# A change to a kernel

A Trainium2 kernel in raw Bass for eight cores. Each change is traced through the code before it is run; then its result is given, and at the end why.

## The inputs

From the reference program:

~~~python
kernel_name = 'mk_sandwich_d1_jaxref_1024_b5df21'
~~~

The reference program's inputs, by name, type and shape, before any split over the cores:

~~~text
L0_attn_x: float32 [4, 4096, 1024]
L0_attn_w_qkv: float32 [3072, 1024]
L0_attn_b_qkv: float32 [3072]
L0_attn_w_out: float32 [1024, 1024]
L0_attn_b_out: float32 [1024]
L0_attn_omega: float32 [2, 16, 64, 32]
L0_attn_quad_nodes: float32 [2]
L0_attn_quad_weights: float32 [2]
L0_ffn_rail_maker: float32 [4, 64, 16, 16]
L0_ffn_rail_up_proj: float32 [4, 64, 64, 16]
L0_ffn_w_cproj: float32 [1024, 16384]
~~~

## The kernel

This version passes the check below. Parts that the changes do not touch are left out, as marked.

~~~python
import numpy as np
from collections import Counter
from contextlib import ExitStack
import concourse.bass as bass
import concourse.mybir as mybir
from concourse.bass_utils import run_bass_kernel_spmd
F32 = mybir.dt.float32
BF16 = mybir.dt.bfloat16
AF = mybir.ActivationFunctionType
ALU = mybir.AluOpType
AP = bass.AP
B, T, DM = 4, 4096, 1024
NOWN = 2048
DB = 8
# ... lines 15 to 20 left out
NB, NC = 16, 8
NT = 16
NG = 16
STR = [(g, tb) for tb in range(4) for g in range(2)] + [(g, tb) for g in range(2, NG) for tb in range(4)]
# ... lines 25 to 38 stand in the diff
HEADS = ((0, 6), (6, 12), (12, 16))
def p_order(b):
# ... lines 41 to 50 left out
    own, inner, z_in = NC <= b < NB, a >= NC, z >= NC
# ... lines 52 to 102 left out
    own, inner = NC <= b < NB, a >= NC
# ... lines 104 to 120 left out
P_USE = [u for b in range(-1, NB + 1) for u in p_order(b)]
# ... lines 122 to 127 stand in the diff
    return 4 * b + j + 1
def nk_count(b, h):
    return 2 * b + h + 1 if b < NC else NC + b + 1
def build_nc():
# ... lines 132 to 139 left out
    bvo_row = dram_in("bvo_row", (1, 2 * DM))
# ... lines 141 to 157 left out
    with es:
        def sb(n, shp, dt):
            return es.enter_context(nc.sbuf_tensor(n, list(shp), dt))
# ... lines 161 to 164 left out
        sel2_bf = sb("sel2_bf", (128, 2), BF16)
# ... lines 166 to 173 stand in the diff
        cscale_sb = sb("cscale_sb", (128, 1), F32)
# ... lines 175 to 182 left out
        st2 = sb("st2", (128, 12), F32)
# ... lines 184 to 200 left out
        S = {s: es.enter_context(nc.semaphore("sem_" + s)) for s in SEMS}
        with nc.psum_tensor("psS", [128, 512], F32) as psS, \
             nc.psum_tensor("psX", [128, 1024], F32) as psX, \
             nc.psum_tensor("psF0", [128, 512], F32) as psF0, \
             nc.psum_tensor("psF1", [128, 512], F32) as psF1, \
             nc.psum_tensor("psP0", [128, 512], F32) as psP0, \
             nc.psum_tensor("psP1", [128, 512], F32) as psP1, \
             nc.psum_tensor("psP2", [128, 512], F32) as psP2:
            psF, psP = [psF0, psF1], [psP0, psP1, psP2]
        with nc.psum_tensor("ps_below", [128, 5 * 512], F32), \
             nc.psum_tensor("psPt0", [128, 1024], BF16) as psPt0, \
             nc.psum_tensor("psPt1", [128, 1024], BF16) as psPt1, \
             nc.psum_tensor("psPt2", [128, 1024], BF16) as psPt2:
            psPt = [psPt0, psPt1, psPt2]
# ... lines 215 to 217 left out
        def sba(n, shp, dt):
            return es_attn.enter_context(nc.sbuf_tensor(n, list(shp), dt))
        wk_bf = sba("wk_bf", (128, DB * 1024), BF16)
        wv_bf = sba("wv_bf", (128, DB * 1024), BF16)
        wq_bf = sba("wq_bf", (128, DB * 1024), BF16)
# ... lines 223 to 228 stand in the diff
        va = [sba("va0", (128, 2 * 1056), BF16), sba("va1", (128, 2 * 1056), BF16)]
        kT = [sba("kT0", (128, 2048), BF16), sba("kT1", (128, 2048), BF16)]
        pk = sba("pk", (128, 1024), F32)
        eK = sba("eK", (128, 1024), BF16)
        sK = sba("sK", (128, 1024), BF16)
# ... lines 234 to 244 left out
        kf = sbo("kf", (128, 2048), BF16)
        ctx = [sbo("ctx0", (128, DM), BF16), sbo("ctx1", (128, DM), BF16)]
        ctxT = [sbo("ctxT0", (128, DM), BF16), sbo("ctxT1", (128, DM), BF16)]
        Am = sbo("Am", (128, 2 * 1024), BF16)
        ao = [sbo("ao0", (128, 512), F32), sbo("ao1", (128, 512), F32)]
# ... lines 250 to 258 stand in the diff
        l3 = [sb("l3_%d" % i, (128, 4 * 1024), BF16) for i in range(2)]
# ... lines 260 to 264 left out
        def tensor_program(t):
            n = Counter()
            heldP, heldF = {}, {}
            def p_bank(use, freed, count):
                assert P_USE[n["P"]] == use
                n["P"] += 1
                k = P_BANK[use]
                if k in heldP:
                    t.wait_ge(S[heldP[k][0]], heldP[k][1])
                heldP[k] = (freed, count)
                return k
            def f_bank(use, freed, count):
# ... lines 277 to 281 left out
                heldF[k] = (freed, count)
                return psF[k]
            def turn(bank, src):
                for db in range(DB):
                    m = t.transpose(psPt[bank][:, db * 128:(db + 1) * 128],
# ... lines 287 to 302 stand in the diff
                bank = p_bank(("TL", 0, k), "a_tl", k + 1)
                t.wait_ge(S["v_lt"], k + 1)
                turn(bank, lnt[k % 2]).then_inc(S["p_tl"], 1)
            def proj(k, w, b, i, jj):
                for db in range(DB):
                    c = db * 1024 + (2 * i + jj) * 128
                    m = t.matmul(psP[k][:, jj * 256:(jj + 1) * 256], w[:, c:c + 128],
                                 AP(xT[b % 2], db * 128, [[2048, 128], [1024, 2], [1, 128]]),
                                 start=(db == 0), stop=(db == DB - 1))
                return m
            def proj_k(b, i, jj):
# ... lines 314 to 323 stand in the diff
                        t.wait_ge(S["dwk1"], 16)
                m = proj(P_BANK["K", b, i], wk_bf, b, i, jj)
                if jj:
                    m.then_inc(S["p_k"], 1)
            def proj_q(b, i, jj):
                if jj == 0:
                    p_bank(("Q", b, i), "a_zq", 4 * (b - NC) + i + 1)
                    if b == NC and i == 0:
                        t.wait_ge(S["dwq"], 16)
                m = proj(P_BANK["Q", b, i], wq_bf, b, i, jj)
                if jj:
                    m.then_inc(S["p_q"], 1)
# ... lines 336 to 355 stand in the diff
                for hf in halves:
                    for tt in range(2):
                        for q in range(4):
                            sc, c = (4 * hf + q) * 256 + tt * 128, 16 * hf + 8 * tt + 2 * q
                            m = t.matmul(ps[:, c:c + 2], sq[:, sc:sc + 128], sel2_bf[:, :],
                                         start=True, stop=True)
                m.then_inc(S["p_nk"], 1)
            def om_k(b, u):
                h, tt = u // 2, u % 2
                ps = f_bank(("MK", b, u), "v_znk", 4 * b + u + 1)
# ... lines 366 to 372 left out
            def norm_q(b):
                ps = f_bank(("NQ", b, 0), "v_nq", b - NC + 1)
                t.wait_ge(S["a_sqq"], 2 * (b - NC) + 2)
# ... lines 376 to 387 left out
            def spread_q(a, i):
                ps = f_bank(("BQ", a, i), "v_znq", 4 * (a - NC) + i + 1)
                t.wait_ge(S["a_rnq"], a - NC + 1)
                spread(ps, rnQ, i).then_inc(S["p_bq"], 1)
# ... lines 392 to 398 left out
            def om_q(a, i):
                ps = f_bank(("MQ", a, i), "a_fq", 4 * (a - NC) + i + 1)
                t.wait_ge(S["v_znq"], 4 * (a - NC) + i + 1)
# ... lines 402 to 408 stand in the diff
                    for hh in range(2):
                        kw = {} if hh == 0 else {"tile_position": (0, 64)}
                        kc = c * 1024 + p * 128 + hh * 64
                        vc = c * 1056 + (2 * p + hh) * 66
# ... lines 413 to 416 left out
                m.then_inc(S["p_S"], 1)
            def key_sums(a, c, chunks):
                n["ks"] += 1
                ps = f_bank(("KS", a, c), "v_ks", n["ks"])
# ... lines 421 to 426 left out
                m.then_inc(S["p_ks"], 1)
            def scores(a, c, h):
                k = 4 * (a - NC) + 2 * c + h
# ... lines 430 to 436 stand in the diff
                    for hh in range(2):
                        kw = {} if hh == 0 else {"tile_position": (64, 0)}
                        m = t.matmul(psX[:, hh * 512 + pp * 128:hh * 512 + pp * 128 + 128],
                                     kf[hh * 64:hh * 64 + 64, k0:k0 + 128],
                                     qf[hh * 64:hh * 64 + 64, s0:s0 + 128],
                                     start=True, stop=True, **kw)
                m.then_inc(S["p_x"], 1)
            def context(a, c, g):
                u = 6 * (a - NC) + 3 * c + g
                ps = psP[p_bank(("C", a, 3 * c + g), "v_ctx", u + 1)]
                t.wait_ge(S["v_A"], 4 * (a - NC) + 2 * c + (1 if g == 0 else 2))
                t.wait_ge(S["a_S"], 1 + 2 * (a - NC) + c)
                t.wait_ge(S["v_ks"], NC + 2 * (a - NC) + c)
                h0, h1 = HEADS[g]
                for p in range(h0 // 2, h1 // 2):
# ... lines 452 to 454 left out
                    for e in range(2):
                        ca = (p // 4) * 1024 + e * 512 + (p % 4) * 128
                        vc = c * 1056 + (2 * p + e) * 66
                        m = t.matmul(ps[:, o + 65 * e:o + 65 * e + 65], Am[:, ca:ca + 128],
                                     va[a % 2][:, vc:vc + 65], start=False, stop=(e == 1))
                m.then_inc(S["p_c"], 1)
# ... lines 461 to 478 stand in the diff
                else:
                    t.wait_ge(S["drt"], 32)
# ... lines 481 to 490 left out
            t.wait_ge(S["deye"], 16)
# ... lines 492 to 497 left out
            t.wait_ge(S["dcst"], 16 * 2)
# ... lines 499 to 571 left out
            for b in range(NC, NB):
                a, z = b - 1, b - 2
                inner, z_in = a >= NC, z >= NC
# ... lines 575 to 725 left out
            def late_tl(k):
                t.wait_ge(S["a_ge"], n["ra"])
                t.wait_ge(S["v_lt"], k + 1)
                turn(0, lnt[k % 2]).then_inc(S["p_tl"], 1)
                n["tl"] = k + 1
            def c_proj(T):
# ... lines 732 to 737 left out
                for cc in range(8):
                    if tt == 0 and cc % 4 == 0:
                        t.wait_ge(S["a_ge"], 2 * st + cc // 4 + 1)
                    for oh in range(2):
                        c = (T % 2) * 1024 + oh * 512
                        m = t.matmul(psB[:, c:c + 512],
                                     hb[st % 3][:, cc * 512 + tt * 128:cc * 512 + tt * 128 + 128],
# ... lines 745 to 754 stand in the diff
            n["tl"] = NA
# ... lines 756 to 763 left out
        def vector_program(v):
            def stats(dst, src, slot):
                v.bn_stats(st6[:, 12 * slot:12 * slot + 6], src[:, 0:512])
                v.bn_stats(st6[:, 12 * slot + 6:12 * slot + 12], src[:, 512:1024])
                v.drain()
                return v.bn_aggr(dst, st6[:, 12 * slot:12 * slot + 12])
            def ln1_stats(b, tt):
                v.wait_ge(S["dxl%d" % tt], 16 * (b + 1))
                stats(mv1[:, 2 * tt:2 * tt + 2], xl[tt], tt).then_inc(S["v_st1"], 1)
            def ln1_apply(b, tt):
                v.wait_ge(S["a_rs1"], b + 1)
                if b:
                    v.wait_ge(S["p_tx"], 2 * (b - 1) + tt + 1)
                v.tensor_scalar(lnx[tt][:, :], xl[tt][:, :], mv1[:, 2 * tt:2 * tt + 1],
                                rs1[:, 2 + tt:3 + tt], op0=ALU.subtract,
                                op1=ALU.mult).then_inc(S["v_lnx"], 1)
            def tx(b, tt):
                v.wait_ge(S["p_tx"], 2 * b + tt + 1)
                if b >= 2:
# ... lines 783 to 799 stand in the diff
                v.tensor_scalar(nrmK[:, c], psF[F_BANK["NK", b, h]][:, c],
                                1e-24, NSCALE, op0=ALU.max, op1=ALU.mult).then_inc(S["v_nk"], 1)
            def norm_q(b):
                v.wait_ge(S["p_nq"], b - NC + 1)
                v.tensor_scalar(nrmQ[:, :], psF[F_BANK["NQ", b, 0]][:, 0:256], 1e-24, NSCALE,
                                op0=ALU.max, op1=ALU.mult).then_inc(S["v_nq"], 1)
# ... lines 806 to 816 left out
            def zn_q(a, i):
                u = 4 * (a - NC) + i
                v.wait_ge(S["p_bq"], u + 1)
# ... lines 820 to 823 left out
            def feat_k(b, h):
                v.wait_ge(S["a_fk"], 2 * b + h + 1)
                if h == 0 and b >= 2:
                    v.wait_ge(S["p_S"], 2 * (b - 1))
                    v.wait_ge(S["p_ks"], b - 1 if b - 2 < NC else NC + 2 * (b - 1 - NC))
                v.tensor_scalar(eK[:, :], eK[:, :], E20, EM20, op0=ALU.min, op1=ALU.max)
                v.drain()
                v.tensor_tensor(AP(kT[b % 2], h * 512, [[2048, 128], [1024, 2], [1, 512]]),
                                AP(sK, 0, [[1024, 128], [512, 2], [1, 512]]),
                                AP(eK, 0, [[1024, 128], [512, 2], [1, 512]]),
                                op=ALU.mult).then_inc(S["v_fk"], 1)
            def feat_q(a, i):
                v.wait_ge(S["a_fq"], 4 * (a - NC) + i + 1)
                if a > NC and i == 0:
                    v.wait_ge(S["p_c"], 6 * (a - NC))
                e = eQ[:, (i % 2) * 512:(i % 2) * 512 + 512]
                s = sQ[:, (i % 2) * 512:(i % 2) * 512 + 512]
                v.tensor_scalar(e, e, E20, EM20, op0=ALU.min, op1=ALU.max)
                v.drain()
                v.tensor_tensor(qf[:, i * 512:i * 512 + 512], s, e,
                                op=ALU.mult).then_inc(S["v_fq"], 1)
# ... lines 845 to 851 left out
            def mask(a, c, h):
                k = 4 * (a - NC) + 2 * c + h
                v.wait_ge(S["p_x"], k + 1)
                if k >= 2:
                    v.wait_ge(S["p_c"], 6 * (a - NC) + 3 * (c - 1) + (2 if h == 0 else 3))
                v.tensor_tensor(AP(Am, h * 1024, [[2048, 128], [128, 8], [1, 128]]),
                                AP(psX, 0, [[1024, 128], [128, 8], [1, 128]]),
                                AP(tri_bf, 0, [[128, 128], [0, 8], [1, 128]]),
                                op=ALU.mult).then_inc(S["v_A"], 1)
            def context(a, c, g):
# ... lines 862 to 864 left out
                ps = psP[P_BANK["C", a, 3 * c + g]]
                v.wait_ge(S["p_c"], u + 1)
                if a > NC and g == 0:
                    v.wait_ge(S["p_tc"], 2 * (a - 1 - NC) + c + 1)
                v.tensor_scalar(dnm[:, 0:nh], AP(ps, 64, [[512, 128], [65, nh]]), 1e-6, None, op0=ALU.max)
                v.drain()
                v.reciprocal(dnm[:, 6:6 + nh], dnm[:, 0:nh])
                v.drain()
                v.tensor_tensor(AP(ctx[c], h0 * 64, [[DM, 128], [64, nh], [1, 64]]),
# ... lines 874 to 886 stand in the diff
            def out_resid(k):
                r = k % 2
                v.wait_ge(S["a_r2"], k + 1)
                v.wait_ge(S["dai%d" % r], 16 * (k // 2 + 1))
                v.wait_ge(S["dxt%d" % r], 16 * (k // 2 + 1))
                v.scalar_tensor_tensor(xt[r][:, :], ai[r][:, :], rs2[:, NT + k:NT + k + 1], xt[r][:, :],
                                       op0=ALU.mult, op1=ALU.add).then_inc(S["v_x1"], 1)
                v.tensor_tensor(cm2[:, k:k + 1], mv2[:, 2 * k:2 * k + 1], rs2[:, NT + k:NT + k + 1],
                                op=ALU.mult)
            def out_stats(k):
                v.drain()
                stats(mv3[:, 2 * (k % 2):2 * (k % 2) + 2], xt[k % 2], k % 2).then_inc(S["v_s3"], 1)
            def out_norm(k):
                tt = k % 2
                v.wait_ge(S["a_r3"], k + 1)
                if k >= 2:
                    v.wait_ge(S["p_tl"], k - 1)
                v.tensor_scalar(lnt[tt][:, :], xt[k % 2][:, :], mv3[:, 2 * tt:2 * tt + 1],
                                rs3[:, 2 + tt:3 + tt], op0=ALU.subtract,
                                op1=ALU.mult).then_inc(S["v_lt"], 1)
# ... lines 907 to 911 left out
                                op=ALU.mult).then_inc(S["v_rb"], 1)
# ... lines 913 to 919 stand in the diff
            ln1_stats(0, 1)
            ln1_apply(0, 0)
            ln1_apply(0, 1)
            tx(0, 0)
# ... lines 924 to 926 left out
            v.wait_ge(S["din"], 16 * 3)
            v.tensor_scalar(small_f[:, 0:3], qnw_sb[:, 0:3], 0.0, None, op0=ALU.max)
            v.drain()
            v.tensor_scalar(small_f[:, 3:6], small_f[:, 0:3], 2.0, 1e-18, op0=ALU.mult,
                            op1=ALU.max)
# ... lines 932 to 941 stand in the diff
            v.tensor_scalar(svecs[:, 6:9], small_f[:, 0:3], INV_SQRT32, None, op0=ALU.mult)
            v.drain()
            v.tensor_scalar(svecs[:, 9:12], svecs[:, 6:9], cscale_sb[:, 0:1], None,
                            op0=ALU.mult).then_inc(S["v_cst"], 1)
# ... lines 946 to 963 left out
# ... lines 964 to 975 stand in the diff
# ... lines 976 to 978 left out
# ... lines 979 to 993 stand in the diff
                a, z = b - 1, b - 2
                inner, nxt, z_in = a >= NC, b + 1 < NB, z >= NC
# ... lines 996 to 1008 stand in the diff
                    feat_q(a, 0)
                    zn_q(a, 2)
# ... lines 1011 to 1035 stand in the diff
                    mask(a, 1, 0)
# ... lines 1037 to 1046 left out
                if inner:
# ... lines 1048 to 1055 stand in the diff
                if inner:
# ... lines 1057 to 1083 stand in the diff
            mask(a, 1, 0)
            context(a, 0, 1)
# ... lines 1086 to 1101 stand in the diff
                r = tile % 4
# ... lines 1103 to 1105 left out
                v.tensor_tensor(oacc[:, c + h0:c + h1], oacc[:, c + h0:c + h1], x1t[r][:, h0:h1],
                                op=ALU.add).then_inc(S["v_fin"], 1)
            def last_bias(tile):
                r = tile % 4
                v.wait_ge(S["a_rf"], tile + 1)
                v.scalar_tensor_tensor(rsf[:, 8 + r:9 + r], smf[:, 4 + r:5 + r], rsf[:, 4 + r:5 + r],
                                       cm2[:, tile:tile + 1], op0=ALU.mult,
                                       op1=ALU.subtract).then_inc(S["v_nmf"], 1)
# ... lines 1114 to 1154 left out
        def scalar_program(a_):
            a = a_
            def rstd(ready, count, var, tmp, out, done, eps=EPS):
                a.wait_ge(S[ready], count)
                a.activation(tmp, var, AF.Ln, bias=EPS)
                a.drain()
                a.activation(out, tmp, AF.Exp, scale=-0.5).then_inc(S[done], 1)
            def ln1_rstd(b):
                rstd("v_st1", 2 * b + 2, AP(mv1, 1, [[4, 128], [2, 2]]), rs1[:, 0:2], rs1[:, 2:4], "a_rs1")
            def evict(z, ps, i, col):
                for jj in range(2):
                    c = i * 512 + jj * 256
                    m = a.activation(z[:, c:c + 256], ps[:, jj * 256:jj * 256 + 256], AF.Identity,
                                     bias=bqkv_sb[:, col + 2 * i + jj:col + 1 + 2 * i + jj])
# ... lines 1169 to 1177 stand in the diff
                    a.wait_ge(S["p_mk"], 4 * (b - 1) + 2 * (i // 2) + 2)
                evict(zK, psP[P_BANK["K", b, i]], i, 8).then_inc(S["a_zk"], 1)
            def evict_q(b, i):
                a.wait_ge(S["p_q"], 4 * (b - NC) + i + 1)
                if b > NC:
                    a.wait_ge(S["v_znq"], 4 * (b - NC - 1) + i + 1)
                evict(zQ, psP[P_BANK["Q", b, i]], i, 0).then_inc(S["a_zq"], 1)
            def square_k(b, j):
                a.drain()
                if b > NC:
                    a.wait_ge(S["p_nq"], b - NC)
# ... lines 1189 to 1192 left out
            def square_q(b, j):
                a.drain()
# ... lines 1195 to 1204 left out
            def inv_q(b):
# ... lines 1206 to 1208 left out
                a.activation(rnQ[:, :], nrmQ[:, :], AF.Exp, scale=-0.5,
                             bias=cst_b[:, 2:3]).then_inc(S["a_rnq"], 1)
            def feat_k(b, h):
                a.wait_ge(S["v_znk"], 4 * b + 2 * h + 2)
                if b or h:
                    a.wait_ge(S["v_fk"], 2 * b + h)
                w = 9 if b < NC else 6
                for r in range(2):
                    e, q, x = (AP(y, 32 * r, [[1024, 128], [64, 16], [1, 32]]) for y in (eK, sK, pk))
                    a.activation(e, x, AF.Exp, bias=svecs[:, 4 + r:5 + r], scale=svecs[:, 1 + r:2 + r])
                    m = a.activation(q, x, AF.Square, scale=svecs[:, w + 1 + r:w + 2 + r])
                m.then_inc(S["a_fk"], 1)
            def feat_q(q, i):
                u = 4 * (q - NC) + i
                r = slice((i % 2) * 512, (i % 2) * 512 + 512)
                a.wait_ge(S["p_mq"], u + 1)
                if u >= 2:
                    a.wait_ge(S["v_fq"], u - 1)
                ps = psF[F_BANK["MQ", q, i]]
# ... lines 1228 to 1252 stand in the diff
            def rstd3(k):
                tt = k % 2
                rstd("v_s3", k + 1, mv3[:, 2 * tt + 1:2 * tt + 2], rs3[:, tt:tt + 1],
                     rs3[:, 2 + tt:3 + tt], "a_r3")
            def rstd3_two(k):
                a.wait_ge(S["v_s3"], k + 2)
                a.activation(rs3[:, 0:2], AP(mv3, 1, [[4, 128], [2, 2]]), AF.Ln, bias=EPS)
                a.drain()
                a.activation(rs3[:, 2:4], rs3[:, 0:2], AF.Exp, scale=-0.5).then_inc(S["a_r3"], 2)
            def tl(k):
                a.wait_ge(S["p_tl"], k + 1)
                if k < 4:
                    if k:
                        a.wait_ge(S["dl3"], 16 * k)
                    a.copy(stg[:, :], psPt[P_BANK["TL", 0, k]][:, :]).then_inc(S["a_tl"], 1)
                else:
                    bank = P_BANK["TL", 0, k] if k < NA else 0
                    if k == 4:
                        a.wait_ge(S["p_v"], 4 * NB)
                    a.copy(l3[k // 4][:, (k % 4) * 1024:(k % 4) * 1024 + 1024],
                           psPt[bank][:, :]).then_inc(S["a_tl"], 1)
# ... lines 1274 to 1280 left out
                             AF.Gelu).then_inc(S["a_ge"], 1)
# ... lines 1282 to 1289 stand in the diff
            square_k(0, 0)
            a.wait_ge(S["v_sv"], 1)
            a.activation(small_f[:, 9:12], small_f[:, 3:6], AF.Ln)
            a.drain()
            a.activation(svecs[:, 0:3], small_f[:, 9:12], AF.Exp, scale=0.5)
            a.activation(small_f[:, 3:6], small_f[:, 6:9], AF.Ln)
            a.drain()
            a.activation(small_f[:, 0:3], small_f[:, 3:6], AF.Exp,
                         scale=0.25).then_inc(S["a_sv"], 1)
# ... lines 1299 to 1302 left out
            a.wait_ge(S["v_cst"], 1)
# ... lines 1304 to 1309 left out
            feat_k(0, 1)
            evict_k(1, 3)
# ... lines 1312 to 1328 stand in the diff
                square_k(b, 0)
                ln1_rstd(b + 1)
                evict_k(b, 2)
# ... lines 1332 to 1374 stand in the diff
                    tl(k - 1)
                feat_k(b, 1)
# ... lines 1377 to 1382 left out
                square_q(b, 0)
# ... lines 1384 to 1389 stand in the diff
                square_q(b, 1)
# ... lines 1391 to 1418 stand in the diff
            def last_rstd(tile):
# ... lines 1420 to 1423 left out
                a.drain()
                a.activation(rsf[:, r:r + 1], smf[:, 8 + r:9 + r], AF.Ln, bias=EPS, scale=1.0 / DM)
                a.drain()
# ... lines 1427 to 1450 left out
        def sync_program(s):
            for tt in range(2):
                s.dma_start(xl[tt][:, :], tok(x_carry, tt)).then_inc(S["dxl%d" % tt], 16)
            for sbuf, dr in ((qnw_sb, qnw_col), (bqkv_sb, bqkv_c), (cscale_sb, cscale)):
                s.dma_start(sbuf[:, :], dr[:, :]).then_inc(S["din"], 16)
            def x_load(b, tt):
                if b:
                    s.wait_ge(S["v_lnx"], 2 * (b - 1) + tt + 1)
                src = tok(x_carry, 2 * b + tt) if b < NC else tok(x_own, 2 * (b - NC) + tt)
# ... lines 1460 to 1473 stand in the diff
                    spill(b - 2, 3)
# ... lines 1475 to 1483 left out
            s.wait_ge(S["p_v"], 4 * NB)
# ... lines 1485 to 1488 left out
            s.wait_ge(S["v_lt"], NT)
# ... lines 1490 to 1506 left out
        def gpsimd_program(g):
# ... lines 1508 to 1510 left out
            g.dma_start(eye_bf[:, :], c_eye[:, :]).then_inc(S["deye"], 16)
# ... lines 1512 to 1515 left out
            for sbuf, dr in ((sel2_bf, c_sel2), (omega_bf, omega_bd)):
                g.dma_start(sbuf[:, :], dr[:, :]).then_inc(S["dcst"], 16)
            for j in range(2):
                g.dma_start(AP(wv_bf, j * 512, [[DB * 1024, 128], [1024, 8], [1, 512]]),
                            AP(wqkvT, 2048 + j * 512, [[3072, 128], [128 * 3072, 8], [1, 512]])
                            ).then_inc(S["dwv%d" % j], 16)
# ... lines 1522 to 1528 stand in the diff
            g.dma_start(dst, src).then_inc(S["dwq"], 16)
            g.dma_start(AP(wout_bf, 0, [[DB * 1024, 128], [1024, 8], [1, 1024]]),
                        AP(woutT, 0, [[1024, 128], [128 * 1024, 8], [1, 1024]])
                        ).then_inc(S["dwo"], 16)
# ... lines 1533 to 1536 left out
            def tile_in(k):
                r = k % 2
                if k >= 2:
                    g.wait_ge(S["v_x1"], k - 1)
# ... lines 1541 to 1543 left out
                if k >= 2:
                    g.wait_ge(S["dx1%d" % r], 16 * (k // 2))
                    g.wait_ge(S["v_lt"], k - 1)
# ... lines 1547 to 1588 left out
def stage_inputs(L0_attn_x, L0_attn_w_qkv, L0_attn_b_qkv, L0_attn_w_out,
# ... lines 1590 to 1596 left out
    bvo_row = np.ascontiguousarray(np.concatenate(
# ... lines 1598 to 1664 left out
~~~

## The check

Each version is built for the chip and then run in the instruction-level simulator with its race detector on. The run must end, and the outputs must be finite and agree with the reference within bounds. A version can fail by a data race, a semaphore race, a deadlock, NaN or inf, wrong values, a read of memory that it has not written, or a refusal by the build. The simulator fills memory that was never written with NaN and refuses most reads of bytes that still belong to an earlier tile. The race detector takes semaphore waits and drains, with what follows from them, as order. Queue order serves between TensorE's matmuls and transposes, except in the row-tile case below; on another engine it does not order a compute instruction's write after an earlier compute instruction's read, whatever the distance. It also counts as data races, when nothing orders them, two engines on one PSUM bank and 32-partition quadrant, reads included; two matmuls from different row tiles of one tiling mode into one bank and quadrant; and two Pool instructions in which different Q7 cores both read or both write the same 16 partitions, the cores being counted from each operand's start partition. A wait on an engine's compute instruction covers its earlier compute instructions. Most reads of SBUF or PSUM bytes last written under another tensor's name are refused, padding included.

## Change 1, to the kernel above

~~~diff
--- before.py
+++ after.py
@@ -25,14 +25,14 @@
 NSTR = len(STR)
 NA = 6
 SEMS = (
-    "din", "deye", "dcst", "dcs2", "dwk0", "dwk1", "dwv0", "dwv1", "dwq", "dwo", "drt", "dbf", "dlo",
+    "din", "deye", "dcst", "dcs2", "dwk0", "dwk1", "dwv0", "dwv1", "dwq", "dwo", "drt", "dbf",
     "dxl0", "dxl1", "dao0", "dao1", "dai0", "dai1", "dxt0", "dxt1", "dx10", "dx11", "dl3",
     "dwc0", "dwc1", "dlt", "dxr0", "dxr1", "dxr2", "dxr3", "dout",
-    "v_sv", "a_sv", "v_ini", "a_hi", "v_lo", "v_cst", "v_st1", "a_rs1", "v_lnx", "p_tx", "v_tx", "a_tx",
+    "v_sv", "a_sv", "v_ini", "v_cst", "v_st1", "a_rs1", "v_lnx", "p_tx", "v_tx", "a_tx",
     "p_k", "a_zk", "a_sqk", "p_nk", "v_nk", "a_rnk", "p_mk", "v_znk", "a_fk", "v_fk",
-    "p_tk", "v_tk", "p_q", "a_zq", "a_sqq", "p_nq", "v_nq", "a_rnq", "p_bq", "v_znq", "p_mq",
-    "a_fq", "v_fq", "p_v", "a_v", "p_S", "a_S", "p_ks", "v_ks", "p_x", "v_A", "p_c", "v_ctx",
-    "p_tc", "v_tc", "p_o", "a_o", "v_sh", "v_s2", "a_r2", "v_x1", "v_s3", "a_r3", "v_lt",
+    "p_tk", "a_tk", "p_q", "a_zq", "a_sqq", "p_nq", "v_nq", "a_rnq", "p_bq", "v_znq", "p_mq",
+    "a_fq", "v_fq", "p_v", "v_v", "p_S", "a_S", "p_ks", "v_ks", "p_x", "v_A", "p_c", "v_ctx",
+    "p_tc", "a_tc", "p_o", "v_o", "v_s2", "a_r2", "v_x1", "v_s3", "a_r3", "v_lt",
     "p_tl", "a_tl", "p_rb", "v_rb", "p_ra", "a_ge", "p_cp", "v_oa", "v_sm", "a_rf", "v_nmf",
     "a_ap", "v_fin",
 )
@@ -122,6 +122,12 @@
 F_USE = [u for b in range(NB + 1) for u in f_order(b)]
 P_BANK = {u: i % 3 for i, u in enumerate(P_USE)}
 F_BANK = {u: i % 2 for i, u in enumerate(F_USE)}
+def tx_done(b, tt):
+    if b < 2:
+        return "v_tx", 2 * b + tt + 1
+    if b <= NC:
+        return ("v_tx", b + 3) if tt == 0 else ("a_tx", b - 1)
+    return "a_tx", NC - 1 + 2 * (b - NC - 1) + tt + 1
 def v_count(b, j):
     if b < 2:
         return 4 * (j // 2) + 2 * b + j % 2 + 1
@@ -166,8 +172,6 @@
         eye_bf = sb("eye_bf", (128, 128), BF16)
         tri_bf = sb("tri_bf", (128, 128), BF16)
         diagmask_bf = sb("diagmask_bf", (128, 128), BF16)
-        biasrows = sb("biasrows", (2, 2 * DM), BF16)
-        ones2 = sb("ones2", (2, 128), BF16)
         onec = sb("onec", (128, 1), BF16)
         bqkv_sb = sb("bqkv_sb", (128, 16), F32)
         svecs = sb("svecs", (128, 12), F32)
@@ -223,6 +227,7 @@
         wout_bf = sba("wout_bf", (128, DB * 1024), BF16)
         xl = [sba("xl0", (128, DM), F32), sba("xl1", (128, DM), F32)]
         lnx = [sba("lnx0", (128, DM), BF16), sba("lnx1", (128, DM), BF16)]
+        bvo = sba("bvo", (128, 2 * DM), F32)
         xT = [sba("xT0", (128, 2048), BF16), sba("xT1", (128, 2048), BF16)]
         zK = sba("zK", (128, 2048), BF16)
         sq = sba("sq", (128, 2048), BF16)
@@ -250,9 +255,6 @@
         stg = sbo("stg", (128, DM), BF16)
         es_own.close()
         with nc.sbuf_tensor("rut_bf", [16, 16384], BF16) as rut_bf:
-            pass
-        with nc.sbuf_tensor("bvo_f", [1, 2 * DM], F32) as bvo_f, \
-             nc.sbuf_tensor("bvo_lo", [1, 2 * DM], BF16) as bvo_lo:
             pass
         es_attn.close()
         wc0 = sb("wc0", (128, 8 * 1024), BF16)
@@ -287,16 +289,15 @@
                                     src[:, db * 128:(db + 1) * 128], eye_bf[:, :])
                 return m
             def tx(b, tt):
-                freed = ("v_tx", 2 * b + tt + 1) if b <= NC else ("a_tx", 2 * (b - NC - 1) + tt + 1)
-                k = p_bank(("TX", b, tt), *freed)
+                k = p_bank(("TX", b, tt), *tx_done(b, tt))
                 t.wait_ge(S["v_lnx"], 2 * b + tt + 1)
                 turn(k, lnx[tt]).then_inc(S["p_tx"], 1)
             def tk(a, c):
-                k = p_bank(("TK", a, c), "v_tk", 2 * (a - NC) + c + 1)
+                k = p_bank(("TK", a, c), "a_tk", 2 * (a - NC) + c + 1)
                 t.wait_ge(S["v_fk"], 2 * a + 2)
                 turn(k, kT[a % 2][:, c * 1024:c * 1024 + 1024]).then_inc(S["p_tk"], 1)
             def tc(a, c):
-                k = p_bank(("TC", a, c), "v_tc", 2 * (a - NC) + c + 1)
+                k = p_bank(("TC", a, c), "a_tc", 2 * (a - NC) + c + 1)
                 t.wait_ge(S["v_ctx"], 6 * (a - NC) + 3 * c + 3)
                 turn(k, ctx[c]).then_inc(S["p_tc"], 1)
             def tl(k):
@@ -314,10 +315,9 @@
                 if jj == 0:
                     p_bank(("K", b, i), "a_zk", 4 * b + i + 1)
                     if i == 0:
-                        if b <= NC:
-                            t.wait_ge(S["v_tx"], 2 * b + 2)
-                        else:
-                            t.wait_ge(S["a_tx"], 2 * (b - NC))
+                        for tt in range(2):
+                            done, count = tx_done(b, tt)
+                            t.wait_ge(S[done], count)
                     if b == 0 and i == 0:
                         t.wait_ge(S["dwk0"], 16)
                     if b == 0 and i == 2:
@@ -336,20 +336,16 @@
             def proj_v(b, j, part):
                 oh, tt = j // 2, j % 2
                 if part == 0:
-                    p_bank(("V", b, j), "a_v", v_count(b, j))
+                    p_bank(("V", b, j), "v_v", v_count(b, j))
                     if b == 0 and tt == 0:
                         t.wait_ge(S["dwv%d" % oh], 16)
-                    if b == 0 and j == 0:
-                        t.wait_ge(S["a_hi"], 1)
-                        t.wait_ge(S["dlo"], 16)
                 ps = psP[P_BANK["V", b, j]]
                 for db in range(4 * part, 4 * part + 4):
-                    t.matmul(ps[:, :], xT[b % 2][:, tt * 1024 + db * 128:tt * 1024 + db * 128 + 128],
-                             wv_bf[:, db * 1024 + oh * 512:db * 1024 + oh * 512 + 512],
-                             start=(db == 0), stop=False)
+                    m = t.matmul(ps[:, :], xT[b % 2][:, tt * 1024 + db * 128:tt * 1024 + db * 128 + 128],
+                                 wv_bf[:, db * 1024 + oh * 512:db * 1024 + oh * 512 + 512],
+                                 start=(db == 0), stop=(db == 7))
                 if part:
-                    t.matmul(ps[:, :], ones2[:, :], biasrows[:, oh * 512:oh * 512 + 512],
-                             start=False, stop=True).then_inc(S["p_v"], 1)
+                    m.then_inc(S["p_v"], 1)
             def norm_k(b, h, halves):
                 ps = f_bank(("NK", b, h), "v_nk", nk_count(b, h))
                 t.wait_ge(S["a_sqk"], 2 * b + halves[-1] + 1)
@@ -402,7 +398,7 @@
                 om(ps, znQ, i).then_inc(S["p_mq"], 1)
             def state(a, c):
                 t.wait_ge(S["v_fk"], 2 * a + 2)
-                t.wait_ge(S["a_v"], v_count(a, 3))
+                t.wait_ge(S["v_v"], v_count(a, 3))
                 if a >= NC:
                     t.wait_ge(S["a_S"], 1 + 2 * (a - NC) + c)
                 for p in range(8):
@@ -430,7 +426,7 @@
                 if k:
                     t.wait_ge(S["v_A"], k)
                 t.wait_ge(S["v_fq"], 4 * (a - NC) + 2 * h + 2)
-                t.wait_ge(S["v_tk"], 2 * (a - NC) + c + 1)
+                t.wait_ge(S["a_tk"], 2 * (a - NC) + c + 1)
                 for pp in range(4):
                     s0 = (4 * h + pp) * 256 + c * 128
                     k0 = c * 1024 + (4 * h + pp) * 128
@@ -461,18 +457,17 @@
             def outp(a, j, part):
                 tt, oh = j // 2, j % 2
                 if part == 0:
-                    p_bank(("O", a, j), "a_o", 4 * (a - NC) + j + 1)
-                    t.wait_ge(S["v_tc"], 2 * (a - NC) + tt + 1)
+                    p_bank(("O", a, j), "v_o", 4 * (a - NC) + j + 1)
+                    t.wait_ge(S["a_tc"], 2 * (a - NC) + tt + 1)
                     if a == NC and j == 0:
                         t.wait_ge(S["dwo"], 16)
                 ps = psP[P_BANK["O", a, j]]
                 for db in range(4 * part, 4 * part + 4):
-                    t.matmul(ps[:, :], ctxT[tt][:, db * 128:db * 128 + 128],
-                             wout_bf[:, db * 1024 + oh * 512:db * 1024 + oh * 512 + 512],
-                             start=(db == 0), stop=False)
+                    m = t.matmul(ps[:, :], ctxT[tt][:, db * 128:db * 128 + 128],
+                                 wout_bf[:, db * 1024 + oh * 512:db * 1024 + oh * 512 + 512],
+                                 start=(db == 0), stop=(db == 7))
                 if part:
-                    t.matmul(ps[:, :], ones2[:, :], biasrows[:, 1024 + oh * 512:1536 + oh * 512],
-                             start=False, stop=True).then_inc(S["p_o"], 1)
+                    m.then_inc(S["p_o"], 1)
             def rails_build(r):
                 if r:
                     t.wait_ge(S["v_rb"], r)
@@ -745,10 +740,10 @@
                                      wcb[grp % 2][:, cc * 1024 + oh * 512:cc * 1024 + oh * 512 + 512],
                                      start=(cc == 0), stop=(cc == 7))
                 m.then_inc(S["p_cp"], 1)
-            t.wait_ge(S["a_o"], 4 * NC)
+            t.wait_ge(S["v_o"], 4 * NC)
             t.wait_ge(S["v_A"], 4 * NC)
             t.wait_ge(S["v_ctx"], 6 * NC)
-            t.wait_ge(S["v_tc"], 2 * NC)
+            t.wait_ge(S["a_tc"], 2 * NC)
             t.wait_ge(S["v_ks"], NC + 2 * NC - 1)
             t.wait_ge(S["a_fq"], 4 * NC)
             t.wait_ge(S["a_S"], 1 + 2 * NC - 1)
@@ -783,17 +778,15 @@
                     v.wait_ge(S["p_v"], v_count(b - 2, 3))
                 v.tensor_copy(xT[b % 2][:, tt * 1024:tt * 1024 + 1024],
                               psPt[P_BANK["TX", b, tt]][:, :]).then_inc(S["v_tx"], 1)
-            def tk(a, c):
-                v.wait_ge(S["p_tk"], 2 * (a - NC) + c + 1)
-                if a > NC:
-                    v.wait_ge(S["p_x"], 4 * (a - NC))
-                v.tensor_copy(kf[:, c * 1024:c * 1024 + 1024],
-                              psPt[P_BANK["TK", a, c]][:, :]).then_inc(S["v_tk"], 1)
-            def tc(a, c):
-                v.wait_ge(S["p_tc"], 2 * (a - NC) + c + 1)
-                if a > NC:
-                    v.wait_ge(S["p_o"], 4 * (a - 1 - NC) + 2 * c + 2)
-                v.tensor_copy(ctxT[c][:, :], psPt[P_BANK["TC", a, c]][:, :]).then_inc(S["v_tc"], 1)
+            def evict_v(b, j):
+                oh, tt = j // 2, j % 2
+                v.wait_ge(S["p_v"], v_count(b, j))
+                if b == 0 and j == 0:
+                    v.wait_ge(S["dbf"], 16)
+                v.tensor_tensor(AP(va[b % 2], tt * 1056 + oh * 528, [[2 * 1056, 128], [66, 8], [1, 64]]),
+                                AP(psP[P_BANK["V", b, j]], 0, [[512, 128], [64, 8], [1, 64]]),
+                                AP(bvo, oh * 512, [[2 * DM, 128], [64, 8], [1, 64]]),
+                                op=ALU.add).then_inc(S["v_v"], 1)
             def norm_k(b, h, halves):
                 c = slice(16 * halves[0], 16 * halves[-1] + 16)
                 v.wait_ge(S["p_nk"], nk_count(b, h))
@@ -874,13 +867,17 @@
                                 AP(ps, 0, [[512, 128], [65, nh], [1, 64]]),
                                 AP(dnm, 6, [[12, 128], [1, nh], [0, 64]]),
                                 op=ALU.mult).then_inc(S["v_ctx"], 1)
-            def o_stats(a, j):
+            def out_half(a, j):
                 hh, oh = 4 * (a - NC) + j, j % 2
                 k = hh // 2
-                v.wait_ge(S["a_o"], hh + 1)
-                if oh == 0 and k:
-                    v.drain()
-                v.bn_stats(st2[:, 6 * oh:6 * oh + 6], ao[oh][:, :]).then_inc(S["v_sh"], 1)
+                v.wait_ge(S["p_o"], hh + 1)
+                if hh >= 2:
+                    v.wait_ge(S["dao%d" % oh], 16 * k)
+                v.tensor_tensor(ao[oh][:, :], psP[P_BANK["O", a, j]][:, :],
+                                bvo[:, DM + oh * 512:DM + oh * 512 + 512],
+                                op=ALU.add).then_inc(S["v_o"], 1)
+                v.drain()
+                v.bn_stats(st2[:, 6 * oh:6 * oh + 6], ao[oh][:, :])
                 if oh:
                     v.drain()
                     v.bn_aggr(mv2[:, 2 * k:2 * k + 2], st2[:, 0:12]).then_inc(S["v_s2"], 1)
@@ -913,7 +910,6 @@
             v.memset(small_f[:, 0:12], 1.0)
             v.memset(cst_b[:, 0:1], EPS)
             v.memset(cst_b[:, 2:3], LN_NS_HALF)
-            v.memset(ones2[:, :], 1.0)
             v.memset(onec[:, :], 1.0)
             v.memset(kc_run[:, :], 0.0).then_inc(S["v_ini"], 1)
             ln1_stats(0, 0)
@@ -932,10 +928,6 @@
             v.tensor_scalar(svecs[:, 3:6], qnw_sb[:, 0:3], -1.0, None, op0=ALU.mult)
             v.tensor_scalar(small_f[:, 6:9], qnw_sb[:, 3:6], 0.0, 1e-18, op0=ALU.max,
                             op1=ALU.max).then_inc(S["v_sv"], 1)
-            v.wait_ge(S["dbf"], 16)
-            v.wait_ge(S["a_hi"], 1)
-            v.tensor_tensor(bvo_lo[:, :], bvo_f[:, :], biasrows[0:1, :],
-                            op=ALU.subtract).then_inc(S["v_lo"], 1)
             ln1_apply(1, 0)
             ln1_apply(1, 1)
             v.wait_ge(S["a_sv"], 1)
@@ -964,12 +956,19 @@
             norm_k(1, 1, (1,))
             ln1_apply(2, 0)
             ln1_apply(2, 1)
+            evict_v(0, 0)
+            evict_v(0, 1)
+            evict_v(1, 0)
             feat_k(1, 0)
             zn_k(1, 2)
+            evict_v(1, 1)
             zn_k(1, 3)
+            evict_v(0, 2)
+            evict_v(0, 3)
             tx(2, 0)
-            tx(2, 1)
+            evict_v(1, 2)
             feat_k(1, 1)
+            evict_v(1, 3)
             key_sums(0, 0, 1)
             for b in range(2, NC):
                 a = b - 1
@@ -979,15 +978,18 @@
                 zn_k(b, 0)
                 zn_k(b, 1)
                 ln1_apply(b + 1, 0)
+                evict_v(b, 0)
                 ln1_apply(b + 1, 1)
                 if 2 <= b < 6:
                     rails_build(b - 2)
+                evict_v(b, 1)
                 norm_k(b, 1, (1,))
+                feat_k(b, 0)
                 tx(b + 1, 0)
-                feat_k(b, 0)
+                evict_v(b, 2)
                 zn_k(b, 2)
                 zn_k(b, 3)
-                tx(b + 1, 1)
+                evict_v(b, 3)
                 key_sums(a, 0, b)
                 feat_k(b, 1)
             for b in range(NC, NB):
@@ -996,13 +998,8 @@
                 ks = NC + 2 * (a - NC)
                 k = b - NC - 2
                 if inner:
-                    tk(a, 0)
                     zn_q(a, 0)
                     zn_q(a, 1)
-                if z_in:
-                    tc(z, 1)
-                if inner:
-                    tk(a, 1)
                 if k >= 1:
                     out_norm(k - 1)
                 if inner:
@@ -1011,25 +1008,30 @@
                     feat_q(a, 1)
                     zn_q(a, 3)
                 if z_in:
-                    o_stats(z, 2)
+                    out_half(z, 2)
                 if nxt:
                     ln1_stats(b + 1, 0)
                 if inner:
                     feat_q(a, 2)
                 if z_in:
-                    o_stats(z, 3)
+                    out_half(z, 3)
                 norm_k(b, 0, (0, 1))
                 if inner:
+                    feat_q(a, 3)
+                evict_v(b, 0)
+                if inner:
                     mask(a, 0, 0)
-                    feat_q(a, 3)
                 zn_k(b, 0)
+                evict_v(b, 1)
                 zn_k(b, 1)
                 if inner:
                     mask(a, 0, 1)
+                evict_v(b, 2)
                 if nxt:
                     ln1_stats(b + 1, 1)
                 feat_k(b, 0)
                 zn_k(b, 2)
+                evict_v(b, 3)
                 zn_k(b, 3)
                 if inner:
                     context(a, 0, 0)
@@ -1048,8 +1050,6 @@
                     mask(a, 1, 1)
                 if nxt:
                     ln1_apply(b + 1, 1)
-                if inner:
-                    tc(a, 0)
                 feat_k(b, 1)
                 if k >= 0:
                     out_stats(k)
@@ -1057,27 +1057,24 @@
                     context(a, 1, 0)
                     context(a, 1, 1)
                     context(a, 1, 2)
-                    o_stats(a, 0)
+                    out_half(a, 0)
                     key_sums(a, 1, ks + 2)
                 norm_q(b)
                 if inner:
-                    o_stats(a, 1)
+                    out_half(a, 1)
             a, z = NB - 1, NB - 2
-            tk(a, 0)
             zn_q(a, 0)
             zn_q(a, 1)
-            tc(z, 1)
-            tk(a, 1)
             out_norm(5)
             feat_q(a, 0)
             zn_q(a, 2)
             feat_q(a, 1)
             zn_q(a, 3)
             mask(a, 0, 0)
-            o_stats(z, 2)
+            out_half(z, 2)
             feat_q(a, 2)
             feat_q(a, 3)
-            o_stats(z, 3)
+            out_half(z, 3)
             out_resid(6)
             mask(a, 0, 1)
             context(a, 0, 0)
@@ -1086,16 +1083,14 @@
             context(a, 0, 2)
             key_sums(a, 0, NC + 2 * (a - NC) + 1)
             mask(a, 1, 1)
-            tc(a, 0)
             context(a, 1, 0)
             context(a, 1, 1)
             context(a, 1, 2)
-            tc(a, 1)
             out_stats(6)
             out_resid(7)
             out_stats(7)
             for j in range(4):
-                o_stats(a, j)
+                out_half(a, j)
             out_norm(6)
             out_norm(7)
             def add_x1(tile, h0, h1):
@@ -1169,9 +1164,23 @@
                 return m
             def tx(b, tt):
                 a.wait_ge(S["p_tx"], 2 * b + tt + 1)
-                a.wait_ge(S["p_q" if b - 2 >= NC else "p_v"], 4 * (b - 2 - NC) + 4 if b - 2 >= NC else 4 * (b - 2) + 4)
+                if b - 2 >= NC:
+                    a.wait_ge(S["p_q"], 4 * (b - 2 - NC) + 4)
+                else:
+                    a.wait_ge(S["p_v"], v_count(b - 2, 3))
                 a.copy(xT[b % 2][:, tt * 1024:tt * 1024 + 1024],
                        psPt[P_BANK["TX", b, tt]][:, :]).then_inc(S["a_tx"], 1)
+            def tk(q, c):
+                a.wait_ge(S["p_tk"], 2 * (q - NC) + c + 1)
+                if q > NC:
+                    a.wait_ge(S["p_x"], 4 * (q - NC))
+                a.copy(kf[:, c * 1024:c * 1024 + 1024],
+                       psPt[P_BANK["TK", q, c]][:, :]).then_inc(S["a_tk"], 1)
+            def tc(q, c):
+                a.wait_ge(S["p_tc"], 2 * (q - NC) + c + 1)
+                if q > NC:
+                    a.wait_ge(S["p_o"], 4 * (q - 1 - NC) + 2 * c + 2)
+                a.copy(ctxT[c][:, :], psPt[P_BANK["TC", q, c]][:, :]).then_inc(S["a_tc"], 1)
             def evict_k(b, i):
                 a.wait_ge(S["p_k"], 4 * b + i + 1)
                 if b:
@@ -1228,25 +1237,12 @@
                 a.activation(eQ[:, r], ps[:, :], AF.Exp, bias=svecs[:, 3:4], scale=svecs[:, 0:1])
                 a.activation(sQ[:, r], ps[:, :], AF.Square,
                              scale=svecs[:, 6:7]).then_inc(S["a_fq"], 1)
-            def evict_v(b, j):
-                oh, tt = j // 2, j % 2
-                a.wait_ge(S["p_v"], v_count(b, j))
-                a.copy(AP(va[b % 2], tt * 1056 + oh * 528, [[2 * 1056, 128], [66, 8], [1, 64]]),
-                       AP(psP[P_BANK["V", b, j]], 0, [[512, 128], [64, 8], [1, 64]])
-                       ).then_inc(S["a_v"], 1)
             def state(count):
                 a.wait_ge(S["p_S"], count)
                 a.copy(AP(S_sb, 0, [[1056, 64], [132, 8], [1, 64]]),
                        AP(psS, 0, [[512, 64], [64, 8], [1, 64]]))
                 a.copy(AP(S_sb, 64 * 1056 + 66, [[1056, 64], [132, 8], [1, 64]]),
                        AP(psS, 64 * 512, [[512, 64], [64, 8], [1, 64]])).then_inc(S["a_S"], 1)
-            def evict_o(q, j):
-                hh, oh = 4 * (q - NC) + j, j % 2
-                a.wait_ge(S["p_o"], hh + 1)
-                if hh >= 2:
-                    a.wait_ge(S["v_sh"], hh - 1)
-                    a.wait_ge(S["dao%d" % oh], 16 * (hh // 2))
-                a.copy(ao[oh][:, :], psP[P_BANK["O", q, j]][:, :]).then_inc(S["a_o"], 1)
             def rstd2(k):
                 rstd("v_s2", k + 1, mv2[:, 2 * k + 1:2 * k + 2], rs2[:, k:k + 1],
                      rs2[:, NT + k:NT + k + 1], "a_r2")
@@ -1282,8 +1278,6 @@
             a.wait_ge(S["v_ini"], 1)
             a.activation(small_f[:, 9:12], small_f[:, 0:3], AF.Ln)
             ln1_rstd(0)
-            a.wait_ge(S["dbf"], 16)
-            a.copy(biasrows[0:1, :], bvo_f[:, :]).then_inc(S["a_hi"], 1)
             ln1_rstd(1)
             evict_k(0, 0)
             evict_k(0, 1)
@@ -1312,17 +1306,9 @@
             square_k(1, 1)
             inv_k(1, 0, (0,))
             ln1_rstd(2)
-            evict_v(0, 0)
-            evict_v(0, 1)
             feat_k(1, 0)
             inv_k(1, 1, (1,))
-            evict_v(1, 0)
-            evict_v(1, 1)
-            evict_v(0, 2)
-            evict_v(0, 3)
             feat_k(1, 1)
-            evict_v(1, 2)
-            evict_v(1, 3)
             for b in range(2, NC):
                 evict_k(b, 0)
                 evict_k(b, 1)
@@ -1332,43 +1318,38 @@
                 evict_k(b, 3)
                 inv_k(b, 0, (0,))
                 square_k(b, 1)
-                evict_v(b, 0)
-                evict_v(b, 1)
                 feat_k(b, 0)
                 inv_k(b, 1, (1,))
-                evict_v(b, 2)
-                evict_v(b, 3)
+                tx(b + 1, 1)
                 feat_k(b, 1)
             for b in range(NC, NB):
                 q, z = b - 1, b - 2
                 inner, nxt, z_in = q >= NC, b + 1 < NB, z >= NC
                 k = b - NC - 2
                 evict_k(b, 0)
+                if inner:
+                    tk(q, 0)
                 evict_k(b, 1)
+                if z_in:
+                    tc(z, 1)
+                if inner:
+                    tk(q, 1)
                 square_k(b, 0)
                 if inner:
                     feat_q(q, 0)
                 evict_k(b, 2)
                 if inner:
                     feat_q(q, 1)
-                if z_in:
-                    evict_o(z, 2)
                 evict_k(b, 3)
                 square_k(b, 1)
                 if inner:
                     feat_q(q, 2)
-                if z_in:
-                    evict_o(z, 3)
-                evict_v(b, 0)
                 if inner:
                     feat_q(q, 3)
                 inv_k(b, 0, (0, 1))
                 if z_in:
                     rstd2(2 * (z - NC) + 1)
-                evict_v(b, 1)
                 feat_k(b, 0)
-                evict_v(b, 2)
-                evict_v(b, 3)
                 if nxt:
                     ln1_rstd(b + 1)
                 if 0 <= k - 1 < NA:
@@ -1384,6 +1365,8 @@
                 if nxt:
                     tx(b + 1, 0)
                 evict_q(b, 2)
+                if inner:
+                    tc(q, 0)
                 if nxt:
                     tx(b + 1, 1)
                 evict_q(b, 3)
@@ -1391,28 +1374,25 @@
                 if k >= 0:
                     rstd3(k)
                 if inner:
-                    evict_o(q, 0)
                     state(2 * q + 2)
-                    evict_o(q, 1)
                 inv_q(b)
                 if inner:
                     rstd2(2 * (q - NC))
             q, z = NB - 1, NB - 2
+            tk(q, 0)
+            tc(z, 1)
+            tk(q, 1)
             feat_q(q, 0)
             feat_q(q, 1)
-            evict_o(z, 2)
             feat_q(q, 2)
-            evict_o(z, 3)
             feat_q(q, 3)
             rstd2(2 * (z - NC) + 1)
             tl(NA - 1)
             state(2 * q + 1)
-            evict_o(q, 0)
-            evict_o(q, 1)
+            tc(q, 0)
             rstd2(2 * (q - NC))
+            tc(q, 1)
             rstd3_two(6)
-            evict_o(q, 2)
-            evict_o(q, 3)
             rstd2(NT - 1)
             gelu(0)
             gelu(1)
@@ -1460,14 +1440,12 @@
                 s.dma_start(xl[tt][:, :], src).then_inc(S["dxl%d" % tt], 16)
             def spill(a, j):
                 hh, oh = 4 * (a - NC) + j, j % 2
-                s.wait_ge(S["a_o"], hh + 1)
+                s.wait_ge(S["v_o"], hh + 1)
                 s.dma_start(AP(ao_dr, (hh // 2) * 128 * DM + oh * 512, [[DM, 128], [1, 512]]),
                             ao[oh][:, :]).then_inc(S["dao%d" % oh], 16)
-            s.dma_start(bvo_f[:, :], bvo_row[:, :]).then_inc(S["dbf"], 16)
             x_load(1, 0)
             x_load(1, 1)
-            s.wait_ge(S["v_lo"], 1)
-            s.dma_start(biasrows[1:2, :], bvo_lo[:, :]).then_inc(S["dlo"], 16)
+            s.dma_start(bvo[:, :], AP(bvo_row, 0, [[0, 128], [1, 2 * DM]])).then_inc(S["dbf"], 16)
             for b in range(NB):
                 if b - 2 >= NC:
                     spill(b - 2, 2)
@@ -1522,7 +1500,6 @@
             for sbuf, dr in ((tri_bf, c_tri), (diagmask_bf, c_diagmask), (selN_bf, c_selN),
                              (selT_bf, c_selT)):
                 g.dma_start(sbuf[:, :], dr[:, :]).then_inc(S["dcs2"], 16)
-            g.wait_ge(S["dlo"], 16)
             g.dma_start(rmt_bf[:, :], rmt[:, :]).then_inc(S["drt"], 16)
             g.dma_start(rut_bf[:, :], rut[:, :]).then_inc(S["drt"], 16)
             dst, src = wpart(wq_bf, 0, 0, 8)
~~~

### Trace

1. Hunks in order.
   - SEMS: drops `dlo`, `a_hi`, `v_lo`, `v_sh`; renames `v_tk/v_tc/a_v/a_o` to `a_tk/a_tc/v_v/v_o`.
   - `tx_done`: new table of semaphore and count for each xT eviction.
   - Buffers: `biasrows`, `ones2`, `bvo_f`, `bvo_lo` go; `bvo` (128 x 2048 fp32) joins the attention buffers.
   - Tensor `tx`, `tk`, `tc`, `proj_k`: new freed semaphores and waits.
   - Tensor `proj_v`, `outp`: the bias matmul goes; `stop` moves to db 7.
   - `state`, `scores`, late waits: renamed semaphores.
   - Vector: `tk`, `tc` go; `evict_v` and `out_half` come, adding bias from PSUM.
   - Vector prologue: `ones2` memset and `bvo_lo` subtraction go; eight `evict_v` come; `tx(2, 1)` goes.
   - Vector loops: `evict_v` added, `tx(b + 1, 1)` removed for b in 2..7, `tk/tc` removed, `o_stats` becomes `out_half`.
   - Scalar: `tx` waits `v_count`; `tk`, `tc` come; `evict_v`, `evict_o` and the `biasrows` copy go; prologue and loops follow.
   - Sync: `spill` waits `v_o`; `bvo` is loaded by a broadcast; `biasrows` DMA goes.
   - Pool: the `dlo` wait goes.

2. Semaphore names. Printed code using `dlo`, `a_hi`, `v_lo`, `v_sh` is removed along with the names, among it Pool's `g.wait_ge(S["dlo"], 16)`, Tensor's pair in `proj_v`, Vector's `a_hi` wait, Sync's `v_lo` wait, Scalar's `v_sh` wait. This closes for the printed lines.

3. `bvo` load. `s.dma_start(bvo[:, :], AP(bvo_row, 0, [[0, 128], [1, 2 * DM]]))` repeats the source only, and each destination element is named once. The reader waits `v.wait_ge(S["dbf"], 16)` at `b == 0 and j == 0`, the first `evict_v`; later `evict_v` and `out_half` calls follow that on the same Vector stream. The bytes are written under the name `bvo` before the first read. Size: +8192 bytes against -4096 and -256 in permanent buffers; left-out allocations prevent a total.

4. `evict_v` legality. One tensor input is in PSUM (fp32), the other in SBUF, output bf16 in SBUF: at most one PSUM input, which the Trainium skill's PSUM page permits for VectorE. Extents are 8 x 64 on all three. `out_half` has one PSUM input and one SBUF input of 512 columns, also legal. Its `v.drain()` sits between the write of `ao` and `bn_stats`.

5. `proj_v` group: db 0 has start, db 7 has stop, and `part` = 1 runs db 4..7, so `m` is db 7's matmul when `p_v` is incremented. `outp` is alike.

6. `v_v` counts. `v_count` for b < 2 gives (0,0)=1, (0,1)=2, (1,0)=3, (1,1)=4, (0,2)=5, (0,3)=6, (1,2)=7, (1,3)=8. The new Vector prologue calls `evict_v` in exactly that order. For b = 2, `4 * b + j + 1` starts at 9, matching.

7. `tx_done` counts against the evictions. For b < 2 Vector does both halves: `v_tx` 1..4. For 2 <= b <= 8 the table says half 0 is `v_tx` at b + 3 (5..11) and half 1 is `a_tx` at b - 1 (1..7). For b = 9, `a_tx` is 8 and 9.
   - Vector half 0: the prologue has `tx(2, 0)`, giving 5; the loop's `tx(b + 1, 0)` for b = 2..7 gives b = 3..8, reaching 11. This agrees.
   - Scalar half 1: the loop has `tx(b + 1, 1)` for b = 2..7, so b = 3..8: six increments. The table needs seven, the first being (2, 1) at `a_tx` = 1.

8. Who evicts (2, 1)? The Vector prologue now reads `tx(2, 0)`, `evict_v(1, 2)`, `feat_k(1, 1)`, with `- tx(2, 1)` removed. Scalar's prologue after the change reads `ln1_rstd(2)`, `feat_k(1, 0)`, `inv_k(1, 1, (1,))`, `feat_k(1, 1)`, then `for b in range(2, NC):`. No `tx(2, 1)` is added.
   Could a left-out Scalar prologue line already hold it? Those lines are unchanged. In the passing version Vector made that eviction, and Tensor waited for `2 * (b - NC - 1) + tt + 1`, that is 1 for (9, 0). A prologue Scalar increment would have raised `a_tx` to 1 ahead of the real (9, 0) eviction and copied the tile twice. The old counting therefore leaves no such call there.

9. Effect of the missing call. `proj_k(2, 0, 0)` runs `for tt in range(2): done, count = tx_done(b, tt); t.wait_ge(S[done], count)`, which for b = 2 is `v_tx` >= 5 and `a_tx` >= 1. The first increment of `a_tx` on Scalar is now `tx(3, 1)` in loop trip b = 2.
   In that trip Scalar first does `evict_k(2, 0)`, whose wait is `a.wait_ge(S["p_k"], 4 * b + i + 1)` = 9. Blocks 0 and 1 give `p_k` eight increments, one per (b, i) when `jj` is 1. The ninth comes from `proj_k(2, 0, 1)`, after `proj_k(2, 0, 0)` on Tensor.
   So Tensor waits for `a_tx` = 1, which Scalar would make after `evict_k(2, 0..3)`, and Scalar waits for `p_k` = 9, which Tensor would make after its wait. The cycle is closed on every schedule.
   The bank holding TX (2, 1) gives the same wait: `p_bank(("TX", b, tt), *tx_done(b, tt))` records `a_tx` 1 as its release, so its next user would wait for that count too.

10. Could the count be met by another path? `a_tx` is incremented in the printed code only by Scalar's `tx`. Vector's `tx` increments `v_tx`. No printed alternative exists.

11. Earlier faults before this point. `tx(2, 0)` on Vector waits `p_tx` 5 and `p_v` 6; it comes after `evict_v(0, 3)`, which also waited `p_v` 6. The DMAs into `rut_bf` lost their `dlo` wait, but `bvo_f`, which it protected by sharing its bytes, is gone too, and `bvo` is allocated inside the attention scope, below the own-phase area `rut_bf` reuses. No race arises from this.

12. Remaining places. Scalar's `tk` waits `p_tk` and, for later blocks, `p_x`; `tc` waits `p_tc` and `p_o`. `spill` waits `v_o` and `out_half` waits `dao` before reuse. `bvo`'s bytes are reused after `es_attn.close()` by buffers among the left-out lines, reached only long after block 2.

13. Weighing. The bias buffer, its broadcast and the new PSUM reads close on their lines. The moved eviction of xT half (2, 1) was removed from Vector and given to no engine, although Tensor's table expects it on Scalar. The forecast is a hang at block 2, certain on any schedule: Tensor at `a_tx` >= 1, Scalar at `p_k` >= 9.

Verdict before the run: it deadlocks (chance of passing: 3 in 100).

### Result

The version deadlocked.

~~~text
DeadlockException: Deadlock detected!
simulate(): machine quiescent with 5 timeline(s) still parked — deadlock:
  Core 0: PE waits for ACT, ACT waits for PE.
  Core 0: PE is stuck at I-463 (EventSemaphore, just before kernel.py:310): sem_a_tx (Sem140) is 0 and must be >= 1. ACT I-14437 (TensorCopy, kernel.py:1171) would add 1, but comes 42 instructions after I-14395, where ACT is stuck; 19 more instructions would add to it.
  Core 0: ACT is stuck at I-14395 (EventSemaphore, just before kernel.py:1162): sem_p_k (Sem141) is 8 and must be >= 9. PE I-479 (Matmult, kernel.py:310) would add 1, but comes 16 instructions after I-463, where PE is stuck; 55 more instructions would add to it.
  Core 0: DVE is stuck at I-11834 (EventSemaphore, just before kernel.py:793): sem_p_nk (Sem144) is 4 and must be >= 5. PE I-532 (Matmult, kernel.py:356) would add 1, but comes 69 instructions after I-463, where PE is stuck; 19 more instructions would add to it.
  Core 0: SP is stuck at I-16333 (EventSemaphore, just before kernel.py:1440): sem_v_lnx (Sem137) is 6 and must be >= 7. DVE I-11844 (TensorScalarPtr, kernel.py:772) would add 1, but comes 10 instructions after I-11834, where DVE is stuck; 25 more instructions would add to it.
  Core 0: PL is stuck at I-16522 (EventSemaphore, just before kernel.py:1520): sem_v_rb (Sem187) is 0 and must be >= 4. DVE I-11851 (TensorTensor, kernel.py:906) would add 1, but comes 17 instructions after I-11834, where DVE is stuck; 3 more instructions would add to it.
~~~

## Trying a fix

Steps 7 to 9 found it: PE at I-463 needs sem_a_tx >= 1, while ACT at I-14395 needs sem_p_k >= 9 from PE. A repair must supply xT half (2, 1) on Scalar, after feat_k(1, 1), where Vector's evict_v(1, 3) cannot be held up.

~~~diff
--- before.py
+++ after.py
@@ -1310,4 +1310,5 @@
             inv_k(1, 1, (1,))
             feat_k(1, 1)
+            tx(2, 1)
             for b in range(2, NC):
                 evict_k(b, 0)
~~~

The added call makes a_tx 1 before Scalar reaches evict_k(2, 0), and later counts become 2 to 7, then 8 and 9 for block 9, as tx_done asks. It waits for p_tx 6 and p_v 6, both produced before the stop at block 2. The remaining risk is a second fault the hang hid, in the moved tk, tc, evict_v or out_half calls and left-out buffer reuse; the printed counts and drains agree. Chance of passing: 88 in 100.

The patched version passed the check.

The run confirms that the one added call ends the deadlock and that no second fault was hidden behind it; the patched version was not run on a chip. It cures the fault and gives up no part of the change. The place between `inv_k(1, 1, (1,))` and `feat_k(1, 1)`, which would match the loop's order, was not run, so the pass does not show that the later place was needed. Nor must a repair use Scalar: the copy could stay on Vector if `tx_done` and the counts after it were changed to match, which was not run.

## Why change 1 failed

Each entry of a count table needs one call on the engine that it names, made before anything on that engine which depends on a waiter for that entry. `tx_done(2, 1)` returns `("a_tx", b - 1)`, but the change only took `tx(2, 1)` off Vector. Before it, Vector made this copy ahead of its loop and `v_tx` counted it. The cycle consists of semaphore waits in the program itself, so a chip would hang as well; the Trainium skill's page on debugging hangs lists an unsatisfiable set of semaphore waits as a usual cause (not run).

The trace in hindsight. Steps 7 to 9 decided it, and they hold: seven table entries against six Scalar calls, then the cycle that follows.

Step 8 argued about left-out Scalar lines from the old counting; `a_tx` at 0 settles that none of them had incremented it. Step 11 on `rut_bf` and step 12 on the reuse of `bvo` leaned on left-out allocations; the patched version keeps those lines, and no fault was reported there.

To carry over. When a loop's work moves to another engine with a new count table, list the iterations peeled into each prologue and match every table entry to one call on the engine it names.
